# A change to a kernel

A Trainium2 kernel in raw Bass for eight cores. Each change is traced through the code before it is run; then its result is given, and at the end why.

## The inputs

From the reference program:

~~~python
kernel_name = 'mk_recurrent_d1_jaxref_1024_e7d087'
def setup_inputs(seed: int = 0):
    np.random.seed(seed)
    _w = jnp.asarray
    def _L0_attn_setup():
        import jax, jax.numpy as jnp
        import numpy as np
        B, T, V = (4, 4096, 1024)
        NB = 64
        C = 256
        key = jax.random.key(seed)
        ks = jax.random.split(key, 8)
        return {'x': jax.random.normal(ks[0], (B, T, V), dtype=jnp.float32), 'basis': jax.random.normal(ks[1], (V, 2 * NB), dtype=jnp.float32), 'q_coeffs': jax.random.normal(ks[2], (C, 2 * NB), dtype=jnp.float32) * 0.02, 'k_coeffs': jax.random.normal(ks[3], (C, 2 * NB), dtype=jnp.float32) * 0.02, 'v_coeffs': jax.random.normal(ks[4], (C, 2 * NB), dtype=jnp.float32) * 0.02, 'o_coeffs': jax.random.normal(ks[5], (C, 2 * NB), dtype=jnp.float32) * 0.02, 'decay_logit': jnp.float32(3.0), 'out_scale': jnp.float32(0.1)}
    _L0_attn_in = _L0_attn_setup()
    def _L0_ffn_setup():
        import jax, jax.numpy as jnp
        import numpy as np
        B, S, D_MODEL, D_HIDDEN = (4, 2048, 1024, 4096)
        def act_quant(x):
            scale = 127.0 / jnp.clip(jnp.max(jnp.abs(x), axis=-1, keepdims=True), 1e-05)
            return jnp.clip(jnp.round(x * scale), -128, 127) / scale
        def weight_quant(w):
            scale = 1.0 / jnp.clip(jnp.mean(jnp.abs(w)), 1e-05)
            return jnp.clip(jnp.round(w * scale), -1, 1) / scale
        def bit_linear(x, w):
            xq = x + jax.lax.stop_gradient(act_quant(x) - x)
            wq = w + jax.lax.stop_gradient(weight_quant(w) - w)
            return jnp.einsum('bsd,hd->bsh', xq, wq)
        def depthwise_conv1d(x_bcl, w, b):
            y = jax.lax.conv_general_dilated(x_bcl, w, window_strides=(1,), padding=[(1, 1)], dimension_numbers=('NCH', 'OIH', 'NCH'), feature_group_count=x_bcl.shape[1])
            return y + b[None, :, None]
        key = jax.random.key(seed)
        ks = jax.random.split(key, 5)
        lim1 = 1.0 / np.sqrt(D_MODEL)
        lim2 = 1.0 / np.sqrt(D_HIDDEN)
        limc = 1.0 / np.sqrt(3.0)
        return {'x': jax.random.normal(ks[0], (B, S, D_MODEL), dtype=jnp.float32), 'w1': jax.random.uniform(ks[1], (D_HIDDEN, D_MODEL), jnp.float32, -lim1, lim1), 'conv_w': jax.random.uniform(ks[2], (D_HIDDEN, 1, 3), jnp.float32, -limc, limc), 'conv_b': jax.random.uniform(ks[3], (D_HIDDEN,), jnp.float32, -limc, limc), 'w2': jax.random.uniform(ks[4], (D_MODEL, D_HIDDEN), jnp.float32, -lim2, lim2)}
    _L0_ffn_in = _L0_ffn_setup()
    _d = {
        "L0_attn_x": _L0_attn_in["x"],
        "L0_attn_basis": _L0_attn_in["basis"],
        "L0_attn_q_coeffs": _L0_attn_in["q_coeffs"],
        "L0_attn_k_coeffs": _L0_attn_in["k_coeffs"],
        "L0_attn_v_coeffs": _L0_attn_in["v_coeffs"],
        "L0_attn_o_coeffs": _L0_attn_in["o_coeffs"],
        "L0_attn_decay_logit": _L0_attn_in["decay_logit"],
        "L0_attn_out_scale": _L0_attn_in["out_scale"],
        "L0_ffn_w1": _L0_ffn_in["w1"],
        "L0_ffn_conv_w": _L0_ffn_in["conv_w"],
        "L0_ffn_conv_b": _L0_ffn_in["conv_b"],
        "L0_ffn_w2": _L0_ffn_in["w2"],
    }
    _x0 = _d["L0_attn_x"]
    _d["L0_attn_x"] = jax.random.normal(jax.random.fold_in(jax.random.key(seed), 1), (16, 2048, 1024), dtype=_x0.dtype)
    del _x0
    return _d
~~~

## The kernel

This version passes the check below. Parts that the changes do not touch are left out, as marked.

~~~python
import numpy as np
import concourse.bass as bass
import concourse.mybir as mybir
from concourse.bass_utils import run_bass_kernel_spmd
from contextlib import ExitStack
F32 = mybir.dt.float32
BF16 = mybir.dt.bfloat16
F16 = mybir.dt.float16
F8 = mybir.dt.float8e4
I32 = mybir.dt.int32
AF = mybir.ActivationFunctionType
ALU = mybir.AluOpType
AX = mybir.AxisListType
# ... lines 14 to 17 left out
ROWS = NB_BATCH * S_FULL
D = 1024
H = 4096
C = 256
NB = 128
GT = 256
HC = H // 128
DCK = D // 128
HSW = GT + 2
GPB = S_FULL // GT
NG = ROWS // GT
# ... lines 29 to 31 left out
MAGIC = 12582912.0
SEED = float(0x5f3759df)
W1M, SW1, W2M, SW2, LND, DCN, OSC, DVC, DLG, SIG, SE, MSUM = range(12)
VAR, RST, NWT, NMR, MX1, MD1, R1, SCL, MX2, MD2, R2 = range(12, 34, 2)
SCG = 34
# ... lines 37 to 42 left out
def host_consts():
    i = np.arange(128)
    eye = np.eye(128, dtype=np.float32)
    return dict(
        emat=np.maximum(i[:, None] - i[None, :] - 1, 0).astype(np.float32),
        mmat=(i[:, None] > i[None, :]).astype(np.float32),
        eyef=eye,
        onem=np.ones((128, 128), np.float32),
# ... lines 51 to 53 left out
def build_nc():
# ... lines 55 to 57 left out
    for name, shape in [
            ("x", [ROWS, D]), ("basis", [D, NB]), ("basisT", [NB, D]),
            ("qc", [C, NB]), ("kc", [C, NB]), ("vc", [C, NB]),
            ("oc", [C, NB]), ("w1r", [NP, 128, 2048]),
            ("w2r", [NP, 128, 2048]), ("convw", [128, HC * 3]),
            ("convb", [128, HC]), ("dlogit", [1]),
            ("oscale", [1])] + [(k, list(v.shape))
# ... lines 65 to 72 stand in the diff
        return nc.alloc_sbuf_tensor_at("sb_" + name, shape, dtype, offset=offset)
    def sbuf(name, shape, dtype):
        nonlocal top
        size = {F32: 4, I32: 4, BF16: 2, F16: 2, F8: 1}[dtype]
        for s in shape[1:]:
            size *= s
        t = at(name, shape, dtype, top)
        top += (size + 31) // 32 * 32
        return t
    w1q = sbuf("w1q", [128, HC, DCK, 128], F8)
    zone = top
    ring = [sbuf("h%d" % i, [128, HC, HSW], F16) for i in range(3)]
    slot_at = [zone + 16512 * (s // 2) + 8192 * (s % 2) for s in range(6)]
    diag_at = top
    diag = sbuf("diag", [128, HC * 3, 128], F16)
# ... lines 88 to 95 left out
    raw = [at("raw%d" % s, [128, 2048], F32, slot_at[s]) for s in range(14)]
# ... lines 97 to 99 left out
    xqb = sbuf("xqb", [128, 2, D], BF16)
    xqT_at = top
    xqT = [sbuf("xqT%d" % i, [128, DCK, GT], BF16) for i in range(2)]
    basis_f = at("basis_f", [128, DCK, NB], F32, xqT_at)
    basisT_f = at("basisT_f", [128, D], F32, xqT_at + 4096)
    xnT_at = top
    xnT = sbuf("xnT", [128, DCK, GT], BF16)
    coef_f = at("coef_f", [128, 4, 2, NB], F32, xnT_at)
    basis = sbuf("basis", [128, DCK, NB], BF16)
    basisT = sbuf("basisT", [128, D], BF16)
    eyef = sbuf("eyef", [128, 128], F32)
# ... lines 111 to 117 stand in the diff
    mqk = sbuf("mqk", [128, 128], BF16)
    convw = sbuf("convw", [128, HC * 3], F32)
    convb = sbuf("convb", [128, HC], F32)
    cols = sbuf("cols", [128, 40], F32)
    sums = sbuf("sums", [128, 2, 16], F32)
    bst = sbuf("bst", [128, 2, 2, 6], F32)
    mv = sbuf("mv", [128, 2, 2], F32)
    scolb = [sbuf("scolb%d" % i, [128, GT], F32) for i in range(2)]
# ... lines 126 to 132 stand in the diff
    vw = sbuf("vw", [128, 2, 128], BF16)
    xbd = sbuf("xbd", [128, 2, 128], BF16)
# ... lines 135 to 155 stand in the diff
    def col(i, n=1):
        return cols[:, i:i + n]
    def bf(bank):
        return bank[:, 0:512].bitcast(BF16)
    def slot_loads(s, upto):
        order = (PASS1_SLOT + [2, 3] + W2A_SLOT + W2B_SLOT)[:upto]
        return order.count(s)
    N_RE, N_W2A, N_W2B = 16, 18, 34
# ... lines 164 to 168 left out
    def sync_program(y):
        for dst, src in [
                (xin[:, :, :], din["x"][row0(0):row0(0) + GT, :].rearrange(
                    "(a p) d -> p a d", p=128))]:
            y.dma_start(out=dst, in_=src).then_inc(S["xl"], 16)
# ... lines 174 to 186 left out
        for dst, src in consts:
            y.dma_start(out=dst, in_=src,
                        allow_slow_non_contiguous=True).then_inc(S["const"], 16)
# ... lines 190 to 201 left out
        for p in range(-1, NG + 3):
            for m in range(16):
# ... lines 204 to 210 left out
                if 4 <= t < 20:
                    j = t - 4
                    if j < 2:
                        y.wait_ge(S["w1q"], j + 5)
                    else:
                        y.wait_ge(S["ws2"], j - 1)
# ... lines 217 to 219 left out
                if 20 <= t < 36:
                    j = t - 20
                    s = W2B_SLOT[j]
                    if j == 0:
                        y.wait_ge(S["w1q"], 14)
                    elif j < 3:
                        y.wait_ge(S["ws2"], 14 + j)
# ... lines 227 to 229 left out
                    y.dma_start(out=raw[s][:, :], in_=din["w2r"][j]).then_inc(
                        S["raw%d" % s], 16)
                if m in (1, 9) and 0 <= p - 3:
                    i, tl = p - 3, m // 8
                    y.wait_ge(S["fin"], 2 * i + tl + 1)
                    r = row0(i) + tl * 128
                    y.dma_start(out=out_ap[r:r + 128, :],
                                in_=g[:, :]).then_inc(S["st"], 16)
                    if 2 * i + tl + 1 < 2 * NG:
                        load_res(y, 2 * i + tl + 1)
# ... lines 240 to 267 stand in the diff
    def load_x(y, e):
        y.wait_ge(S["xn"], 4 * e)
        y.dma_start(out=xin[:, :, :],
                    in_=din["x"][row0(e):row0(e) + GT, :].rearrange(
                        "(a p) d -> p a d", p=128)).then_inc(S["xl"], 16)
    def load_res(y, k):
        r = row0(k // 2) + (k % 2) * 128
        y.dma_start(out=xres[:, :],
                    in_=din["x"][r:r + 128, :]).then_inc(S["xr"], 16)
    def tensor_program(t):
        t.wait_ge(S["const"], 16 * 16)
        for a, b, o in ((0, 1, 0), (2, 3, 128)):
            for cc in range(2):
                mm = t.matmul(out=psG[:, o:o + 128], lhsT=coef_f[:, a, cc, :],
                              rhs=coef_f[:, b, cc, :], start=(cc == 0),
                              stop=(cc == 1))
        mm.then_inc(S["pcst"], 1)
        t.wait_ge(S["cst"], 1)
        def turn(src, tl, bank, n):
            o = bf(bank)
            for dk in range(DCK):
                mm = t.transpose(out=o[:, dk * 128:(dk + 1) * 128],
                                 in_=src[:, tl, dk * 128:(dk + 1) * 128],
                                 identity=eye_b[:, :])
            mm.then_inc(S["pT"], 1)
        def f1(p, m):
            k = 16 * p + m
            if m == 0:
                t.wait_ge(S["te"], 4 * p + 4)
            if p == 0:
                t.wait_ge(S["w1q"], m + 1)
            if k >= 2:
                t.wait_ge(S["hev"], k - 1)
            for cc in range(2):
                for dk in range(DCK):
                    mm = t.matmul(out=psAB[m % 2][:, cc * 256:(cc + 1) * 256],
                                  lhsT=w1q[:, 2 * m + cc, dk, :],
                                  rhs=xqT[p % 2][:, dk, :],
                                  start=(dk == 0), stop=(dk == DCK - 1))
            mm.then_inc(S["pf1"], 1)
        def cv(i, n):
            if n == 0:
                t.wait_ge(S["rh"], i + 1)
                if i == 2:
                    t.wait_ge(S["re2"], 1)
# ... lines 313 to 319 stand in the diff
                for kk in range(3):
                    mm = t.matmul(out=psCD[n % 2][:, cc * 256:(cc + 1) * 256],
                                  lhsT=diag[:, (2 * n + cc) * 3 + kk, :],
                                  rhs=ring[i % 3][:, 2 * n + cc, kk:kk + GT],
                                  start=(kk == 0), stop=(kk == 2))
            mm.then_inc(S["pcv"], 1)
        def f2(i, k):
            tl, q = k // 8, k % 8
            if tl == 0:
                t.wait_ge(S["hq"], 8 * i + q + 1)
            if q == 0:
                t.wait_ge(S["gate"], 2 * (2 * i + tl))
            for c in range(4 * q, 4 * q + 4):
                for o, bank in ((0, psE), (512, psF)):
                    mm = t.matmul(out=bank[:, 0:512],
                                  lhsT=ring[i % 3][:, c, 1 + tl * 128:
                                                   129 + tl * 128],
                                  rhs=w2q[:, c, o:o + 512],
                                  start=(c == 0), stop=(c == HC - 1))
            mm.then_inc(S["pf2"], 1)
        def sx(i, tl):
            banks = (psH, psG) if tl else (psG, psH)
            t.wait_ge(S["sx"], 2 * (2 * i + tl))
# ... lines 343 to 354 stand in the diff
            e = p + 1
            has_e = 0 <= e < NG
            done = 4 * (p - 3)
            if m in (0, 8) and 0 <= p - 3 < NG:
                sx(p - 3, m // 8)
            if has_e and m == 1:
                t.wait_ge(S["xn"], 4 * e + 2)
# ... lines 362 to 368 stand in the diff
            if has_e and m == 2:
                t.wait_ge(S["xn"], 4 * e + 4)
                if p >= 3:
                    t.wait_ge(S["sx"], done + 2)
                turn(xnb, 0, psH, 1)
            if has_e and m == 3:
                t.wait_ge(S["te"], 4 * e + 2)
                for dk in range(DCK):
                    mm = t.matmul(out=psG[:, 0:256], lhsT=basis[:, dk, :],
# ... lines 378 to 383 stand in the diff
                t.matmul(out=psH[:, 0:16], lhsT=onem[:, :], rhs=sums[:, 1, :],
                         start=True, stop=True).then_inc(S["pm"], 1)
            if m == 4 and 0 <= p - 2 < NG:
                i = p - 2
                t.wait_ge(S["amd"], i + 1)
                if has_e:
                    t.wait_ge(S["te"], 4 * e + 2)
                elif p >= 3:
                    t.wait_ge(S["sx"], done + 2)
                o = psH[:, 0:512].bitcast(F16)
                for tl in range(2):
                    mm = t.transpose(out=o[:, tl * 128:(tl + 1) * 128],
                                     in_=am[:, tl * 128:(tl + 1) * 128],
                                     identity=eye_h[:, :])
# ... lines 398 to 433 stand in the diff
                if not fresh:
                    t.matmul(out=bank[:, 0:128], lhsT=sbf[:, :],
                             rhs=qfT[:, tl * 128:(tl + 1) * 128],
                             start=False, stop=True)
# ... lines 438 to 460 stand in the diff
                if 0 <= p < NG:
                    f1(p, m)
                u = k - 16 - LC
                if 0 <= u < 16 * NG:
                    cv(u // 16, u % 16)
                misc(p, m)
                u = k - 32 - LF
                if 0 <= u < 16 * NG:
                    f2(u // 16, u % 16)
    def vector_program(v):
        n_vs = 0
        def chain(inst):
            nonlocal n_vs
            n_vs += 1
            inst.then_inc(S["vs"], 1)
            v.wait_ge(S["vs"], n_vs)
        def ts(out, in0, s1, s2, op0, op1=None, **kw):
            if op1 is None:
                return v.tensor_scalar(out=out, in0=in0, scalar1=s1, scalar2=s2,
                                       op0=op0, **kw)
            return v.tensor_scalar(out=out, in0=in0, scalar1=s1, scalar2=s2,
                                   op0=op0, op1=op1, **kw)
        v.wait_ge(S["const"], 16 * 16)
# ... lines 484 to 490 left out
        v.tensor_copy(out=wi[:, 0:128], in_=psG[:, 128:256]).then_inc(S["cst"], 1)
        v.wait_ge(S["amsk"], 1)
        v.tensor_tensor(out=dtmask[:, :], in0=dtmask[:, :], in1=mmat[:, :],
                        op=ALU.mult).then_inc(S["cst"], 1)
        v.wait_ge(S["cst"], 2)
        def stats(e, tl):
            v.wait_ge(S["xl"], 16 * (e + 1))
            if tl == 0 and e:
                v.wait_ge(S["nwt"], e)
            for k in range(2):
                inst = v.bn_stats(out=bst[:, tl, k, :],
                                  in_=xin[:, tl, k * 512:(k + 1) * 512])
            chain(inst)
            inst = v.bn_aggr(out=mv[:, tl, :], in_=bst[:, tl, :, :])
# ... lines 505 to 510 left out
            ts(col(RST, 2).bitcast(I32), col(RST, 2).bitcast(I32), -1.0, SEED,
               ALU.mult, ALU.add).then_inc(S["bn"], 1)
        def absmax_x(e, tl):
            v.wait_ge(S["xn"], 4 * e + (1 if tl else 3))
            inst = v.reduce_max(out=col(MX1 + tl), in_=xn32[:, tl, :], axis=AX.X,
                                apply_absolute_value=True)
            if tl == 0:
                chain(inst)
# ... lines 519 to 527 stand in the diff
            chain(ts(xn32[:, tl, :], xn32[:, tl, :], col(R1 + tl), MAGIC,
                     ALU.mult, ALU.add))
            ts(xqb[:, tl, :], xn32[:, tl, :], MAGIC, None,
               ALU.subtract).then_inc(S["xq"], 1)
        def sum_w1(j):
            s = PASS1_SLOT[j]
            v.wait_ge(S["raw%d" % s], 16 * slot_loads(s, j + 1))
            v.reduce_sum(out=sums[:, 0, j:j + 1], in_=raw[s][:, :], axis=AX.X,
                         apply_absolute_value=True).then_inc(S["sum1"], 1)
        def mean_w(w, bank, k):
            v.wait_ge(S["pm"], k)
            chain(v.reduce_sum(out=col(MSUM), in_=bank[:, 0:16], axis=AX.X))
            mslot, sslot = (W2M, SW2) if w else (W1M, SW1)
            chain(ts(col(mslot), col(MSUM), 1.0 / float(D * H), 1e-5,
                     ALU.mult, ALU.max))
            inst = v.reciprocal(out=col(sslot), in_=col(mslot))
            inst.then_inc(S["w2m" if w else "w1m"], 1)
            v.wait_ge(S["w2m" if w else "w1m"], 1)
        def quant_w(w, j):
            if w == 0:
                s = j if j < 14 else j - 12
                dst = w1q[:, 2 * j:2 * j + 2, :, :].rearrange("p a b c -> p (a b c)")
# ... lines 550 to 563 stand in the diff
                v.wait_ge(S["w2q"], 16 if m else 11)
            v.wait_ge(S["pf1"], 16 * p + m + 1)
            v.tensor_tensor(
                out=ring[p % 3][:, 2 * m:2 * m + 2, 1:GT + 1],
                in0=psAB[m % 2][:, 0:512].rearrange("p (a q) -> p a q", a=2),
# ... lines 569 to 608 stand in the diff
                    out=qs[:, :, :], in0=hv,
                    in1=rb.ap().unsqueeze(1).broadcast_to([128, 4, GT]),
                    op=ALU.mult).then_inc(S["qm"], 1)
            else:
                v.wait_ge(S["qm"], 8 * i + k + 1)
                ts(hv, qs[:, :, :], MAGIC, MAGIC, ALU.add,
                   ALU.subtract).then_inc(S["hq"], 1)
        def attention_q(e):
            v.wait_ge(S["v1e"], 3 * e + 3)
            v.tensor_tensor(
                out=qfT[:, :].rearrange("p (a q) -> p a q", a=2),
                in0=psG[:, 0:256].rearrange("p (a q) -> p a q", a=2),
                in1=qrow.ap().unsqueeze(1).broadcast_to([128, 2, 128]),
                op=ALU.mult).then_inc(S["qf"], 1)
        def attention_mask(e):
# ... lines 624 to 635 stand in the diff
            if first(e) and tl == 1:
                inst = v.tensor_copy(out=s32[:, :], in_=bank[:, 128:256])
            else:
                inst = v.scalar_tensor_tensor(
                    out=s32[:, :], in0=s32[:, :], scalar=col(DCN),
                    in1=bank[:, 128:256], op0=ALU.mult, op1=ALU.add)
            inst.then_inc(S["su"], 1)
        def final(i, tl, hh):
            k = 2 * i + tl
            bank = (psG, psH)[hh ^ tl]
            gs = g[:, hh * 512:(hh + 1) * 512]
            v.wait_ge(S["gate"], 2 * k + hh + 1)
            v.wait_ge(S["ps"], 2 * k + hh + 1)
            v.tensor_tensor(out=gs, in0=gs, in1=bank[:, 0:512],
                            op=ALU.mult).then_inc(S["sx"], 1)
        def add_res(i, tl):
            k = 2 * i + tl
            v.wait_ge(S["xr"], 16 * (k + 1))
            v.wait_ge(S["sx"], 2 * k + 2)
            v.tensor_tensor(out=g[:, :], in0=g[:, :], in1=xres[:, :],
                            op=ALU.add).then_inc(S["fin"], 1)
        for p in phases:
            e = p + 1
            has_e = 0 <= e < NG
            has_a = 0 <= p + 2 < NG
            for m in range(16):
# ... lines 662 to 697 left out
                if has_e:
                    if m == 1:
                        absmax_x(e, 1)
                    if m == 2:
                        absmax_x(e, 0)
                        if p >= 0:
                            scale_col(e)
# ... lines 705 to 717 stand in the diff
                    scale_col(0)
    def scalar_program(s):
        def copy(out, in_, **kw):
            return s.activation(out=out, in_=in_, func=AF.Identity, **kw)
        s.wait_ge(S["const"], 16 * 16)
        s.activation(out=col(SIG), in_=col(DLG), func=AF.Sigmoid).then_inc(
            S["acol"], 1)
        s.wait_ge(S["acol"], 1)
        s.activation(out=col(LND), in_=col(SIG), func=AF.Ln).then_inc(S["acol"], 1)
        s.wait_ge(S["acol"], 2)
# ... lines 728 to 730 left out
        s.activation(out=dtmask[:, :], in_=dtmask[:, :], func=AF.Exp,
                     scale=col(LND)).then_inc(S["amsk"], 1)
        s.wait_ge(S["amsk"], 1)
        def norm(e, tl, b16):
            if tl == 1 and not b16:
                s.wait_ge(S["nwt"], e + 1)
                s.wait_ge(S["xl"], 16 * (e + 1))
                if e:
                    s.wait_ge(S["xq"], 2 * e)
                    s.wait_ge(S["pT"], 4 * (e - 1) + 2)
            dst = xnb if b16 else xn32
            copy(dst[:, tl, :], xin[:, tl, :], bias=col(NMR + tl),
                 scale=col(RST + tl)).then_inc(S["xn"], 1)
        def scale_w(w, j):
            if w == 0:
                sl = j if j < 14 else j - 12
                if j >= 14:
                    s.wait_ge(S["raw%d" % sl], 16 * slot_loads(sl, N_RE + j - 13))
                else:
                    s.wait_ge(S["raw%d" % sl], 16 * slot_loads(sl, N_RE))
                s.wait_ge(S["w1m"], 1)
            else:
                sl = W2B_SLOT[j]
                s.wait_ge(S["raw%d" % sl], 16 * slot_loads(sl, N_W2B + j + 1))
                s.wait_ge(S["w2m"], 1)
            copy(raw[sl][:, :], raw[sl][:, :],
                 scale=col(SW2 if w else SW1)).then_inc(
                     S["w2s" if w else "w1s"], 1)
        def sum_w2(j):
            sl = W2A_SLOT[j]
            s.wait_ge(S["raw%d" % sl], 16 * slot_loads(sl, N_W2A + j + 1))
            s.activation(out=raw[sl][:, :], in_=raw[sl][:, :], func=AF.Abs,
                         accum_out=sums[:, 1, j:j + 1]).then_inc(S["ws2"], 1)
        def silu(i, n):
            if n == 0:
                s.wait_ge(S["rh"], min(i + 2, NG))
            s.wait_ge(S["pcv"], 16 * i + n + 1)
            for cc in range(2):
                inst = s.activation(
                    out=ring[i % 3][:, 2 * n + cc, 1:GT + 1],
# ... lines 771 to 780 stand in the diff
                s.activation(out=g[:, hh * 512:(hh + 1) * 512],
                             in_=bank[:, 0:512], func=AF.Silu,
                             scale=col(SCG + 2 * (i % 2) + tl)).then_inc(
                                 S["gate"], 1)
        def turned(e, k):
            tl = 1 - k % 2
# ... lines 787 to 839 stand in the diff
        n_g = 0
        def newton(e):
            gp.wait_ge(S["bn"], e + 1)
            if e:
                gp.wait_ge(S["xn"], 4 * e)
            for _ in range(3):
                step(gp.tensor_tensor(out=col(NWT, 2), in0=col(RST, 2),
                                      in1=col(RST, 2), op=ALU.mult))
# ... lines 848 to 856 left out
            gp.tensor_scalar(out=col(NMR, 2), in0=col(NMR, 2), scalar1=-1.0,
                             scalar2=None, op0=ALU.mult).then_inc(S["nwt"], 1)
        def step(inst):
            nonlocal n_g
            n_g += 1
            inst.then_inc(S["ng"], 1)
            gp.wait_ge(S["ng"], n_g)
        def right_edge(i):
            if first(i):
                if i:
                    gp.wait_ge(S["hev"], 16 * i)
                gp.memset(ring[i % 3][:, :, GT + 1], 0.0).then_inc(S["rh"], 1)
            else:
                gp.wait_ge(S["hev"], 16 * i)
                gp.tensor_copy(out=edge[:, :] if i == 2 else
                               ring[i % 3][:, :, GT + 1],
                               in_=ring[(i - 1) % 3][:, :, 1]).then_inc(S["rh"], 1)
        def left_edge(i, b):
            cs = slice(4 * b, 4 * b + 4)
            if last(i):
                gp.memset(ring[i % 3][:, cs, 0], 0.0).then_inc(S["lh"], 1)
            else:
                gp.wait_ge(S["hev"], 16 * (i + 1) + 2 * b + 2)
                gp.tensor_copy(out=ring[i % 3][:, cs, 0],
                               in_=ring[(i + 1) % 3][:, cs, GT]).then_inc(S["lh"], 1)
        gp.wait_ge(S["cst"], 2)
        for p in phases:
            for m in range(16):
                if m == 0 and 0 <= p < NG and p != 0:
                    right_edge(p)
# ... lines 887 to 899 stand in the diff
                    newton(p + 2)
                if p == 2 and m == 8:
                    gp.wait_ge(S["w2q"], 16)
                    gp.wait_ge(S["rh"], 3)
                    gp.tensor_copy(out=ring[2][:, :, GT + 1],
# ... lines 905 to 913 left out
def kernel(L0_attn_x, L0_attn_basis, L0_attn_q_coeffs, L0_attn_k_coeffs,
# ... lines 915 to 923 left out
    com = dict(
# ... lines 925 to 930 left out
        convw=f32(f32(L0_ffn_conv_w).reshape(HC, 128, 3).transpose(
# ... lines 932 to 946 left out
    return np.concatenate(outs, axis=0)
~~~

## The check

Each version is built for the chip and then run in the instruction-level simulator with its race detector on. The run must end, and the outputs must be finite and agree with the reference within bounds. A version can fail by a data race, a semaphore race, a deadlock, NaN or inf, wrong values, a read of memory that it has not written, or a refusal by the build. The simulator fills memory that was never written with NaN and refuses most reads of bytes that still belong to an earlier tile.

## Change 1, to the kernel above

~~~diff
--- before.py
+++ after.py
@@ -65,8 +65,6 @@
                                 for k, v in host_consts().items()]:
         din[name] = nc.dram_tensor(name, shape, F32, kind="ExternalInput").ap()
     out_ap = nc.dram_tensor("out", [ROWS, D], F32, kind="ExternalOutput").ap()
-    scolD = nc.dram_tensor("scolD", [2, GT], F32, kind="Internal").ap()
-    rD = nc.dram_tensor("rD", [2, GT], F32, kind="Internal").ap()
     ctx = ExitStack()
     top = (nc.sbuf_base + 31) // 32 * 32
     def at(name, shape, dtype, offset):
@@ -111,7 +109,6 @@
     eye_b = sbuf("eye_b", [128, 128], BF16)
     eye_h = sbuf("eye_h", [128, 128], F16)
     onem = sbuf("onem", [128, 128], F32)
-    mmat = sbuf("mmat", [128, 128], F32)
     dtmask = sbuf("dtmask", [128, 128], F32)
     qrow = sbuf("qrow", [128, 128], F32)
     wi = sbuf("wi", [128, 256], BF16)
@@ -126,7 +123,11 @@
     rb = sbuf("rb", [128, GT], F32)
     edge = sbuf("edge", [128, HC], F16)
     am = sbuf("am", [128, GT], F16)
-    amt = sbuf("amt", [128, GT], F16)
+    absb = sbuf("absb", [128, 4, GT], F16)
+    acc_at = top
+    acc = sbuf("acc", [128, 4, GT], F16)
+    mmat = at("mmat", [128, 128], F32, acc_at)
+    dg = sbuf("dg", [128, 2, 128], F32)
     xbT = sbuf("xbT", [128, GT], BF16)
     qmT = sbuf("qmT", [128, GT], BF16)
     qfT = sbuf("qfT", [128, GT], BF16)
@@ -135,21 +136,22 @@
     at_sb = sbuf("at", [128, 2, 128], BF16)
     s32 = sbuf("s32", [128, 128], F32)
     sbf = sbuf("sbf", [128, 128], BF16)
-    uT = [sbuf("uT%d" % i, [128, 2, 128], BF16) for i in range(5)]
+    uT = [sbuf("uT%d" % i, [128, 2, 128], BF16) for i in range(4)]
     assert top <= nc.sbuf_usable_end, top
+    print("top",top,nc.sbuf_usable_end)
     ps = {k: ctx.enter_context(nc.psum_tensor("ps" + k, [128, 512], F32))
           for k in "ABCDEFGH"}
     psAB = [ps["A"], ps["B"]]
     psCD = [ps["C"], ps["D"]]
     psE, psF, psG, psH = ps["E"], ps["F"], ps["G"], ps["H"]
-    names = ["const", "xl", "xr", "st", "scw", "sbc", "rw", "rbc",
+    names = ["const", "xl", "xr", "st",
              "vs", "cst", "sum1", "w1m", "w1q", "w2m", "w2q", "bn", "xq",
-             "scol", "hev", "amd", "r2", "qm", "hq", "qf", "att", "su", "sx",
-             "fin", "amr",
-             "pcst", "pm", "pf1", "pcv", "pf2", "pT", "pXB", "pAM", "pV1",
-             "pV0", "pU", "ps",
-             "acol", "amsk", "w1s", "ws2", "w2s", "xn", "te", "xbe", "v1e",
-             "v0e", "ue", "sb", "sil", "gate",
+             "dgs", "hev", "amd", "dgr", "qm", "hq", "qf", "att", "su", "sx",
+             "fin", "acc",
+             "pcst", "pm", "pf1", "pcv", "pf2", "pT", "pXB", "pSB", "pAM",
+             "pRB", "pV1", "pV0", "pU", "ps",
+             "acol", "amsk", "w1s", "ws2", "w2s", "xn", "te", "xbe", "scb", "rbe",
+             "abs", "v1e", "v0e", "ue", "sb", "sil", "gate",
              "nwt", "ng", "dg", "lh", "rh", "re2"]
     names += ["raw%d" % s for s in range(14)]
     S = {n: ctx.enter_context(nc.semaphore("s_" + n)) for n in names}
@@ -240,28 +242,6 @@
                 if p == 2 and m == 10:
                     y.wait_ge(S["w2q"], 16)
                     load_res(y, 0)
-                e = p + 1
-                if 0 <= e < NG and m == (3 if p >= 0 else 15):
-                    y.wait_ge(S["scol"], e + 1)
-                    y.dma_start(out=scolD[e % 2].rearrange("(t p) -> p t", p=128),
-                                in_=col(SCL, 2),
-                                allow_slow_non_contiguous=True).then_inc(
-                                    S["scw"], 16)
-                    y.wait_ge(S["scw"], 16 * (e + 1))
-                    y.dma_start(out=scolb[e % 2][:, :],
-                                in_=scolD[e % 2].partition_broadcast(128)
-                                ).then_inc(S["sbc"], 16)
-                i = p - 2
-                if 0 <= i < NG and m == 5:
-                    y.wait_ge(S["r2"], i + 1)
-                    y.dma_start(out=rD[i % 2].rearrange("(t p) -> p t", p=128),
-                                in_=col(R2, 2),
-                                allow_slow_non_contiguous=True).then_inc(
-                                    S["rw"], 16)
-                    y.wait_ge(S["rw"], 16 * (i + 1))
-                    y.dma_start(out=rb[:, :],
-                                in_=rD[i % 2].partition_broadcast(128)
-                                ).then_inc(S["rbc"], 16)
                 if p >= 0 and m == 14 and p + 3 < NG:
                     load_x(y, p + 3)
         y.wait_ge(S["st"], 16 * 2 * NG)
@@ -313,7 +293,7 @@
             if n % 2 == 0:
                 t.wait_ge(S["lh"], 8 * i + n // 2 + 1)
             if i == 0:
-                t.wait_ge(S["dg"], 2 * n + 2)
+                t.wait_ge(S["dg"], n // 2 + 1)
             if 16 * i + n >= 2:
                 t.wait_ge(S["sil"], 16 * i + n - 1)
             for cc in range(2):
@@ -343,12 +323,11 @@
             if tl == 0:
                 t.wait_ge(S["te"], min(4 * (i + 3) + 4, 4 * NG))
             else:
-                t.wait_ge(S["ue"], min(2 * (i + 4) + 1, 2 * NG))
-                t.wait_ge(S["su"], min(2 * (i + 4) + 1, 2 * NG))
+                t.wait_ge(S["rbe"], min(i + 2, NG))
+                t.wait_ge(S["v0e"], min(2 * (i + 4) + 2, 2 * NG))
                 t.wait_ge(S["att"], min(i + 5, NG))
-                t.wait_ge(S["amr"], min(i + 2, NG))
             for hh in range(2):
-                t.matmul(out=banks[hh][:, 0:512], lhsT=uT[i % 5][:, tl, :],
+                t.matmul(out=banks[hh][:, 0:512], lhsT=uT[i % 4][:, tl, :],
                          rhs=basisT[:, hh * 512:(hh + 1) * 512],
                          start=True, stop=True).then_inc(S["ps"], 1)
         def misc(p, m):
@@ -362,7 +341,7 @@
                 if e:
                     t.wait_ge(S["te"], 4 * e)
                 if p == 0:
-                    t.wait_ge(S["w1m"], 1)
+                    t.wait_ge(S["scb"], 1)
                 if p >= 3:
                     t.wait_ge(S["sx"], done + 1)
                 turn(xnb, 1, psG, 0)
@@ -378,6 +357,11 @@
                                   rhs=xnT[:, dk, :], start=(dk == 0),
                                   stop=(dk == DCK - 1))
                 mm.then_inc(S["pXB"], 1)
+                if e:
+                    t.wait_ge(S["dgs"], e + 1)
+                    t.matmul(out=psG[:, 256:512], lhsT=onem[:, :],
+                             rhs=dg[:, :, :], start=True,
+                             stop=True).then_inc(S["pSB"], 1)
             if m == 4 and p == 1:
                 t.wait_ge(S["ws2"], 16)
                 t.wait_ge(S["te"], 4 * e + 2)
@@ -398,36 +382,42 @@
                 mm.then_inc(S["pAM"], 1)
             if has_e and m == 5:
                 t.wait_ge(S["xbe"], e + 1)
+                if e:
+                    t.wait_ge(S["scb"], e + 1)
                 t.matmul(out=psG[:, 0:256], lhsT=mqk[:, :], rhs=xbT[:, :],
                          start=True, stop=True)
                 t.matmul(out=psG[:, 256:512], lhsT=xbT[:, 128:256], rhs=wi[:, :],
                          start=True, stop=True).then_inc(S["pV1"], 1)
-            if has_e and m == 6:
+            if m == 6 and 0 <= p - 2 < NG:
+                t.wait_ge(S["dgr"], p - 1)
+                t.matmul(out=psH[:, 0:256], lhsT=onem[:, :], rhs=dg[:, :, :],
+                         start=True, stop=True).then_inc(S["pRB"], 1)
+            if has_e and m == 7:
                 t.wait_ge(S["v1e"], 3 * e + 3)
-                if p == 1:
-                    t.wait_ge(S["w2m"], 1)
-                if p >= 2:
-                    t.wait_ge(S["amr"], p - 1)
-                t.matmul(out=psH[:, 0:256], lhsT=xbT[:, 0:128], rhs=wi[:, :],
+                t.wait_ge(S["qf"], e + 1)
+                t.matmul(out=psG[:, 0:256], lhsT=xbT[:, 0:128], rhs=wi[:, :],
                          start=True, stop=True)
                 for tl in range(2):
-                    mm = t.matmul(out=psH[:, 256 + tl * 128:384 + tl * 128],
+                    mm = t.matmul(out=psG[:, 256 + tl * 128:384 + tl * 128],
                                   lhsT=xbT[:, tl * 128:(tl + 1) * 128],
                                   rhs=qmT[:, tl * 128:(tl + 1) * 128],
                                   start=True, stop=True)
                 mm.then_inc(S["pV0"], 1)
-            if has_e and m in (7, 9):
-                tl = 1 if m == 7 else 0
-                bank = psG if tl else psH
+            if has_e and m in (9, 11):
+                tl = 1 if m == 9 else 0
+                bank = psH if tl else psG
                 t.wait_ge(S["att"], e + 1)
-                t.wait_ge(S["qf"], e + 1)
                 t.wait_ge(S["v0e"], 2 * e + 2)
                 if tl == 0:
                     t.wait_ge(S["sb"], 2 * e + 1)
-                    if p >= 3:
-                        t.wait_ge(S["sx"], done + 3)
                 elif e:
                     t.wait_ge(S["sb"], 2 * e)
+                if p == 1:
+                    t.wait_ge(S["w2m"], 1)
+                if p == 2:
+                    t.wait_ge(S["rbe"], 1)
+                if p >= 3:
+                    t.wait_ge(S["sx"], done + (3 if tl else 4))
                 fresh = first(e) and tl == 1
                 mm = t.matmul(out=bank[:, 0:128], lhsT=vw[:, tl, :],
                               rhs=at_sb[:, tl, :], start=True, stop=fresh)
@@ -438,23 +428,24 @@
                 t.matmul(out=bank[:, 128:256], lhsT=xbd[:, tl, :],
                          rhs=vw[:, tl, :], start=True,
                          stop=True).then_inc(S["pU"], 1)
-            if has_e and m == 10:
+            if has_e and m == 12:
                 t.wait_ge(S["xq"], 2 * e + 1)
                 t.wait_ge(S["ue"], 2 * e + 1)
                 t.wait_ge(S["su"], 2 * e + 1)
-                if p >= 3:
-                    t.wait_ge(S["sx"], done + 4)
-                turn(xqb, 1, psG, 2)
-            if has_e and m == 11:
+                turn(xqb, 1, psH, 2)
+            if has_e and m == 13:
                 t.wait_ge(S["xq"], 2 * e + 2)
                 t.wait_ge(S["ue"], 2 * e + 2)
                 t.wait_ge(S["su"], 2 * e + 2)
-                turn(xqb, 0, psH, 3)
+                turn(xqb, 0, psG, 3)
             if p == -1 and m == 15:
                 t.wait_ge(S["sum1"], 16)
-                t.wait_ge(S["te"], 3)
+                t.wait_ge(S["te"], 4)
                 t.matmul(out=psG[:, 0:16], lhsT=onem[:, :], rhs=sums[:, 0, :],
                          start=True, stop=True).then_inc(S["pm"], 1)
+                t.wait_ge(S["dgs"], 1)
+                t.matmul(out=psG[:, 256:512], lhsT=onem[:, :], rhs=dg[:, :, :],
+                         start=True, stop=True).then_inc(S["pSB"], 1)
         for p in phases:
             for m in range(16):
                 k = 16 * p + m
@@ -519,9 +510,19 @@
                 chain(ts(col(MD1, 2), col(MX1, 2), 1e-5, 1.0 / 127.0,
                          ALU.max, ALU.mult))
                 chain(v.reciprocal(out=col(R1, 2), in_=col(MD1, 2)))
+        def spread(c):
+            return v.tensor_tensor(
+                out=dg[:, :, :],
+                in0=eyef.ap().unsqueeze(1).broadcast_to([128, 2, 128]),
+                in1=col(c, 2).unsqueeze(2).broadcast_to([128, 2, 128]),
+                op=ALU.mult)
         def scale_col(e):
-            ts(col(SCL, 2), col(MD1, 2), col(W1M), None,
-               ALU.mult).then_inc(S["scol"], 1)
+            chain(ts(col(SCL, 2), col(MD1, 2), col(W1M), None, ALU.mult))
+            if e >= 3:
+                v.wait_ge(S["pRB"], min(e - 2, NG))
+            elif e:
+                v.wait_ge(S["pSB"], e)
+            spread(SCL).then_inc(S["dgs"], 1)
         def quant_x(e, tl):
             if e:
                 v.wait_ge(S["pT"], 4 * e)
@@ -550,14 +551,24 @@
             else:
                 s = W2B_SLOT[j]
                 dst = w2q[:, 2 * j:2 * j + 2, :].rearrange("p a b -> p (a b)")
-            v.wait_ge(S["w2s" if w else "w1s"], j + 1)
+            if w == 0 and j % 2:
+                v.wait_ge(S["raw%d" % s], 16 * slot_loads(
+                    s, N_RE + j - 13 if j >= 14 else N_RE))
+                chain(ts(raw[s][:, :], raw[s][:, :], col(SW1), MAGIC,
+                         ALU.mult, ALU.add))
+                chain(ts(raw[s][:, :], raw[s][:, :], MAGIC - 1.0, MAGIC + 1.0,
+                         ALU.max, ALU.min))
+                ts(dst, raw[s][:, :], MAGIC, None, ALU.subtract,
+                   saturate=False).then_inc(S["w1q"], 1)
+                return
+            v.wait_ge(S["w2s" if w else "w1s"], j + 1 if w else j // 2 + 1)
             chain(ts(raw[s][:, :], raw[s][:, :], MAGIC, MAGIC - 1.0,
                      ALU.add, ALU.max))
             ts(dst, raw[s][:, :], MAGIC + 1.0, MAGIC, ALU.min, ALU.subtract,
                saturate=False).then_inc(S["w2q" if w else "w1q"], 1)
         def evict(p, m):
             if m == 0:
-                v.wait_ge(S["sbc"], 16 * (p + 1))
+                v.wait_ge(S["scb"], p + 1)
             if p >= 3:
                 v.wait_ge(S["pf2"], 16 * (p - 3) + 8 + m // 2 + 1)
             if p == 2 and m in (0, 7):
@@ -569,40 +580,41 @@
                 in1=scolb[p % 2].ap().unsqueeze(1).broadcast_to([128, 2, GT]),
                 op=ALU.mult).then_inc(S["hev"], 1)
         def absmax_h(i, b):
-            v.wait_ge(S["sil"], 16 * i + 2 * b + 2)
-            src = ring[i % 3][:, 4 * b:4 * b + 4, 1:GT + 1].rearrange(
-                "p c t -> p t c")
-            if b == 0 and i:
-                v.wait_ge(S["pAM"], i)
-            chain(v.tensor_reduce(out=(amt if b else am)[:, :], in_=src, axis=AX.X,
-                                  op=ALU.max, apply_absolute_value=True))
-            if b:
-                inst = v.tensor_tensor(out=am[:, :], in0=am[:, :], in1=amt[:, :],
-                                       op=ALU.max)
-                if b == 7:
-                    inst.then_inc(S["amd"], 1)
-                else:
-                    chain(inst)
+            if b == 0:
+                return
+            v.wait_ge(S["abs"], 8 * i + b + 1)
+            v.tensor_tensor(out=acc[:, :, :], in0=acc[:, :, :],
+                            in1=absb[:, :, :], op=ALU.max).then_inc(S["acc"], 1)
+            v.wait_ge(S["acc"], 7 * i + b)
+            if b == 7:
+                chain(v.tensor_tensor(out=acc[:, 0:2, :], in0=acc[:, 0:2, :],
+                                      in1=acc[:, 2:4, :], op=ALU.max))
+                if i:
+                    v.wait_ge(S["pAM"], i)
+                v.tensor_tensor(out=am[:, :], in0=acc[:, 0, :], in1=acc[:, 1, :],
+                                op=ALU.max).then_inc(S["amd"], 1)
+                v.wait_ge(S["amd"], i + 1)
         def row_scale(i):
             v.wait_ge(S["pAM"], i + 1)
-            inst = v.tensor_reduce(
+            chain(v.tensor_reduce(
                 out=col(MX2, 2),
                 in_=psH[:, 0:128].bitcast(F16).rearrange("p (a q) -> p a q", a=2),
-                axis=AX.X, op=ALU.max)
-            inst.then_inc(S["amr"], 1)
-            v.wait_ge(S["amr"], i + 1)
+                axis=AX.X, op=ALU.max))
             chain(ts(col(MD2, 2), col(MX2, 2), 1e-5, 1.0 / 127.0,
                      ALU.max, ALU.mult))
-            v.reciprocal(out=col(R2, 2), in_=col(MD2, 2)).then_inc(S["r2"], 1)
+            chain(v.reciprocal(out=col(R2, 2), in_=col(MD2, 2)))
             if i >= 2:
                 v.wait_ge(S["gate"], 4 * (i - 1))
-            chain(ts(col(SCG + 2 * (i % 2), 2), col(MD2, 2), col(W2M), None,
-                     ALU.mult))
+            ts(col(SCG + 2 * (i % 2), 2), col(MD2, 2), col(W2M), None, ALU.mult)
+            v.wait_ge(S["pSB"], min(i + 4, NG))
+            if i + 4 > NG:
+                v.wait_ge(S["pRB"], i)
+            spread(R2).then_inc(S["dgr"], 1)
         def quant_h(i, k, half):
             hv = ring[i % 3][:, 4 * k:4 * k + 4, 1:GT + 1]
             if half == 0:
                 if k == 0:
-                    v.wait_ge(S["rbc"], 16 * (i + 1))
+                    v.wait_ge(S["rbe"], i + 1)
                 if 8 * i + k:
                     v.wait_ge(S["hq"], 8 * i + k)
                 v.tensor_tensor(
@@ -624,12 +636,12 @@
             v.wait_ge(S["v0e"], 2 * e + 2)
             v.tensor_tensor(
                 out=at_sb[:, :, :],
-                in0=psH[:, 256:512].rearrange("p (a q) -> p a q", a=2),
+                in0=psG[:, 256:512].rearrange("p (a q) -> p a q", a=2),
                 in1=dtmask.ap().unsqueeze(1).broadcast_to([128, 2, 128]),
                 op=ALU.mult).then_inc(S["att"], 1)
         def state(e, tl):
             k = 2 * e + (0 if tl else 1)
-            bank = psG if tl else psH
+            bank = psH if tl else psG
             v.wait_ge(S["pU"], k + 1)
             if k:
                 v.wait_ge(S["sb"], k)
@@ -705,13 +717,14 @@
                     if m == 4:
                         quant_x(e, 1)
                     if m == 5:
+                        quant_x(e, 0)
+                    if m == 6:
                         attention_q(e)
-                    if m == 6:
-                        quant_x(e, 0)
+                    if m == 7:
                         attention_mask(e)
-                    if m == 7:
+                    if m == 9:
                         state(e, 1)
-                    if m == 9:
+                    if m == 11:
                         state(e, 0)
                 if p == -1 and m == 15:
                     mean_w(0, psG, 1)
@@ -771,10 +784,28 @@
                     in_=psCD[n % 2][:, cc * 256:(cc + 1) * 256], func=AF.Silu,
                     bias=convb[:, 2 * n + cc:2 * n + cc + 1])
             inst.then_inc(S["sil"], 1)
+        def magnitudes(i, b):
+            if b >= 2:
+                s.wait_ge(S["acc"], 7 * i + b - 1)
+            elif i:
+                s.wait_ge(S["amd"], i)
+            s.wait_ge(S["sil"], 16 * i + 2 * b + 2)
+            s.activation(out=(absb if b else acc)[:, :, :],
+                         in_=ring[i % 3][:, 4 * b:4 * b + 4, 1:GT + 1],
+                         func=AF.Abs).then_inc(S["abs"], 1)
+        def row_out(dst, src, ready, e, done):
+            s.wait_ge(S[ready], e + 1)
+            copy(dst[:, :], src).then_inc(S[done], 1)
+        def state_out(e, tl):
+            n = 2 * e + (0 if tl else 1)
+            s.wait_ge(S["su"], n + 1)
+            copy(uT[e % 4][:, tl, :],
+                 (psH if tl else psG)[:, 0:128]).then_inc(S["ue"], 1)
+            copy(sbf[:, :], s32[:, :]).then_inc(S["sb"], 1)
         def gates(i, tl):
             k = 2 * i + tl
             s.wait_ge(S["pf2"], 16 * i + 8 * tl + 8)
-            s.wait_ge(S["r2"], i + 1)
+            s.wait_ge(S["dgr"], i + 1)
             if k:
                 s.wait_ge(S["st"], 16 * k)
             for hh, bank in enumerate((psE, psF)):
@@ -787,53 +818,57 @@
             dst = xqT[e % 2] if k >= 2 else xnT
             s.wait_ge(S["pT"], 4 * e + k + 1)
             copy(dst[:, :, tl * 128:(tl + 1) * 128],
-                 bf(psH if k % 2 else psG).rearrange("p (a q) -> p a q", a=DCK)
+                 bf(psH if k in (1, 2) else psG).rearrange("p (a q) -> p a q", a=DCK)
                  ).then_inc(S["te"], 1)
         for p in phases:
             e = p + 1
             has_e = 0 <= e < NG
             for m in range(16):
                 k = 16 * p + m
-                if p == 0:
+                if p == 0 and m % 2 == 0:
                     if m == 0:
                         scale_w(0, 0)
-                    if m < 15:
-                        scale_w(0, m + 1)
+                    if m < 14:
+                        scale_w(0, m + 2)
                 if 0 <= k - 5 < 16:
                     sum_w2(k - 5)
                 if 0 <= k - 22 < 16:
                     scale_w(1, k - 22)
                 if m in (0, 8) and 0 <= p - 3 < NG:
                     gates(p - 3, m // 8)
+                if has_e and m in (10, 12):
+                    state_out(e, 1 if m == 10 else 0)
                 u = k - 16 - LC
                 if 0 <= u < 16 * NG:
                     silu(u // 16, u % 16)
+                    if u % 2:
+                        magnitudes(u // 16, u % 16 // 2)
                 if has_e:
                     if m in (1, 2):
                         turned(e, m - 1)
                     if m == 3:
                         s.wait_ge(S["pXB"], e + 1)
                         copy(xbT[:, :], psG[:, 0:256]).then_inc(S["xbe"], 1)
+                        if e:
+                            row_out(scolb[e % 2], psG[:, 256:512], "pSB", e, "scb")
                     if m == 5:
                         s.wait_ge(S["pV1"], e + 1)
                         copy(qmT[:, :], psG[:, 0:256]).then_inc(S["v1e"], 1)
                         copy(vw[:, 1, :], psG[:, 256:384]).then_inc(S["v1e"], 1)
                         copy(xbd[:, 1, :], psG[:, 384:512],
                              scale=col(DVC)).then_inc(S["v1e"], 1)
-                    if m == 6:
+                if m == 6 and 0 <= p - 2 < NG:
+                    row_out(rb, psH[:, 0:256], "pRB", p - 2, "rbe")
+                if has_e:
+                    if m == 7:
                         s.wait_ge(S["pV0"], e + 1)
-                        copy(vw[:, 0, :], psH[:, 0:128]).then_inc(S["v0e"], 1)
-                        copy(xbd[:, 0, :], psH[:, 128:256],
+                        copy(vw[:, 0, :], psG[:, 0:128]).then_inc(S["v0e"], 1)
+                        copy(xbd[:, 0, :], psG[:, 128:256],
                              scale=col(DVC)).then_inc(S["v0e"], 1)
-                    if m in (7, 9):
-                        tl = 1 if m == 7 else 0
-                        n = 2 * e + (0 if tl else 1)
-                        s.wait_ge(S["su"], n + 1)
-                        copy(uT[e % 5][:, tl, :],
-                             (psG if tl else psH)[:, 0:128]).then_inc(S["ue"], 1)
-                        copy(sbf[:, :], s32[:, :]).then_inc(S["sb"], 1)
-                    if m in (10, 11):
-                        turned(e, m - 8)
+                    if m in (12, 13):
+                        turned(e, m - 10)
+                if p == -1 and m == 15:
+                    row_out(scolb[0], psG[:, 256:512], "pSB", 0, "scb")
                 if 0 <= p + 2 < NG and 10 <= m < 14:
                     norm(p + 2, 1 - (m - 10) // 2, (m - 10) % 2 == 1)
     def gpsimd_program(gp):
@@ -887,13 +922,13 @@
                 if p == 0 and m == 12:
                     right_edge(0)
                     gp.wait_ge(S["w1q"], 9)
-                    for c in range(HC):
-                        for kk in range(3):
-                            inst = gp.tensor_scalar(
-                                out=diag[:, 3 * c + kk, :], in0=eye_h[:, :],
-                                scalar1=convw[:, 3 * c + kk:3 * c + kk + 1],
-                                scalar2=None, op0=ALU.mult)
-                        inst.then_inc(S["dg"], 1)
+                    for b in range(8):
+                        gp.tensor_tensor(
+                            out=diag[:, 12 * b:12 * b + 12, :],
+                            in0=eyef.ap().unsqueeze(1).broadcast_to([128, 12, 128]),
+                            in1=convw[:, 12 * b:12 * b + 12].unsqueeze(2
+                                ).broadcast_to([128, 12, 128]),
+                            op=ALU.mult).then_inc(S["dg"], 1)
                 if 1 <= p <= NG and m % 2 == 1:
                     left_edge(p - 1, m // 2)
                 if m == 4 and 0 <= p + 2 < NG:
~~~

### Trace

1. The diff, hunk by hunk:
 - DRAM scratch `scolD` and `rD` go, with the sync block that bounced scales through them (semaphores scol, scw, sbc, r2, rw, rbc).
 - SBUF: `mmat` moves onto `acc`; `absb`, `acc` and `dg` are added; `amt` goes; `uT` drops from five buffers to four.
 - Semaphores added: dgs, dgr, acc, pSB, pRB, scb, rbe, abs. `amr` goes.
 - `cv`: the `dg` wait becomes `n // 2 + 1`.
 - `sx`: new waits on rbe and v0e; `uT[i % 4]`.
 - `misc`: pSB matmul at m 3 into psG[256:512]; pRB matmul at m 6 into psH[0:256]; pV0 moves to m 7 on psG; state matmuls move to m 9 and 11 with banks swapped; xq transposes move to m 12 and 13.
 - Vector: `spread` writes `dg`; `scale_col`, `row_scale`, `absmax_h` and odd-j `quant_w` are rewritten; `evict` waits on scb; `quant_h` waits on rbe.
 - Scalar: `magnitudes`, `row_out`, `state_out`; scaling only of even w1 pieces.
 - GpSimd: diag is built in eight blocks.

2. Space. Added: absb 4*256*2 = 2048 bytes, acc 2048, dg 2*128*4 = 1024, together 5120. Removed: mmat 512, amt 512, one uT 512, together 1536. The growth is 3584 bytes per partition. The declarations of several tensors are left out, so the total cannot be formed; the assertion on `top` guards it.

3. Is `mmat` still whole when read? It shares bytes with `acc`. The vector engine's printed read is `in1=mmat[:, :]`, followed by cst 2. The first write of `acc` is `magnitudes(0, 0)`, after sil 2. That needs pcv, hence hev, hence evictions issued after the vector passed cst 2. The printed read is closed.

4. w1 counts. Scalar at p 0 scales j = 0, 2, then 4, 6, up to 14: eight w1s increments. Vector waits `j // 2 + 1` for even j: j 0 waits 1, j 14 waits 8. Odd j scales raw itself after the slot's load and adds MAGIC in the same operation. The counts agree.

5. Diag. Block b covers chunks 4b to 4b+3, which are columns 12b to 12b+11. `cv(0, n)` uses chunks 2n and 2n+1, in block n // 2. The wait is n // 2 + 1: n 15 waits 8, and eight increments are made. This closes.

6. Magnitudes. b 0 writes acc, b 1 to 7 write absb. Before b 2, scalar waits acc 7i+1, given by the vector's b 1 step. Before b 0 of i ≥ 1 it waits amd i, incremented by the last read of acc. Reuse of absb for b 1 of the next i is covered by the same amd through in-order waits. `abs` reaches 8i+b+1. These close.

7. psG at m 3. The tensor engine ends the basis product with `mm.then_inc(S["pXB"], 1)`. Scalar waits pXB e+1 and reads psG[:, 0:256]. The tensor then waits only dgs e+1 before writing psG[:, 256:512]. Does dgs follow the xbT copy? dgs comes from `scale_col(e)`, which depends on MD1, W1M and earlier dg use, none on xbe. So for e = 1 at p 0 nothing orders the scalar read and the tensor write of one bank. The Trainium skill's PSUM page says two engines on one bank and quadrant collide even on disjoint columns. Whether the two overlap in time depends on whether dgs arrives late, so the harm is possible rather than certain from these lines. At p -1 the pair is safe: dgs 1 follows `mean_w`, which has already read psG.

8. Reuse of `dg`, a single buffer. Its writers are `spread(SCL)` in `scale_col` and `spread(R2)` in `row_scale`. NG: ROWS comes from left-out constants, but x has 16*2048 rows over eight cores, so 4096 rows, and 4096/256 gives NG = 16.
 - e 0: no wait, dgs 1, then pSB 1 at p -1, m 15.
 - e 1 at p 0: waits pSB 1, makes dgs 2; tensor at m 3 makes pSB 2.
 - e 2 at p 1: waits pSB 2, makes dgs 3; tensor makes pSB 3.
 - e 3 at p 2: `v.wait_ge(S["pRB"], min(e - 2, NG))` asks pRB ≥ 1.

9. Who makes pRB 1? The only increment is at m 6 with `0 <= p - 2`, first at p 2, after `t.wait_ge(S["dgr"], p - 1)`, that is dgr ≥ 1. The only dgr increment is at the end of `row_scale`, so `row_scale(0)` must finish. Before its spread it runs `v.wait_ge(S["pSB"], min(i + 4, NG))`, which for i 0 asks pSB ≥ 4.

10. Who makes pSB 4? After e 0, 1, 2 the count is 3. The fourth is at m 3 of p 2, e 3, after `t.wait_ge(S["dgs"], e + 1)`, dgs ≥ 4. dgs is incremented once per `scale_col`, so the fourth is `scale_col(3)`, which is the instruction waiting for pRB 1.

11. Could a left-out call site break this? The call of `row_scale` is not printed, but the circle does not depend on its place: scale_col(3) needs pRB 1, that needs dgr 1, that needs pSB 4, that needs dgs 4, which only scale_col(3) gives. If row_scale(0) were issued first on vector, it would block on pSB 4 instead. Does a previous pRB exist at p 1? m 6 there has p - 2 = -1, so no. The highest pRB available when phase p starts is p - 2 = e - 3, one below the value asked.

12. Weighing. The psG pair of step 7 comes earlier in program order but its overlap depends on timing. The semaphore circle of steps 8 to 11 closes on every schedule, at p 2, well before any group is finished or stored. The forecast is that vector, tensor and then the others stop in phase 2 and the run does not end, with a bank conflict in psG as the lesser possibility.

Verdict before the run: it deadlocks (chance of passing: 3 in 100).

### Result

The version failed with a data race.

~~~text
PsumBankConflict: PSUM bank conflict (core 0): PE WRITE(psG) and the earlier Activation READ(psG) both use PSUM bank 6, partitions 0-31, and nothing orders them: the earlier instruction is Activation instruction #35 and engine PE is only synchronized with Activation instructions through #34.
Prior Instruction I-13551 : ACT Activation out=[dt.bfloat16@sb_xbT_101_set:[[256, 128], [1, 256]]] in=[dt.float32@psG_set:[[512, 128], [1, 256]], 0, 1, 0] func=ActivationFunctionType.Identity  update:S[s_xbe]++1
Current Instruction I-528 :  PE Matmult out=[dt.float32@psG_set+256:[[512, 128], [1, 256]]] in=[dt.float32@sb_dg_100_set:[[256, 128], [1, 256]], dt.float32@sb_onem_81_set:[[128, 128], [1, 128]]] start_tensor_calc=True stop_tensor_calc=True tile_size=(128, 128) tile_position=(0, 0)  update:S[s_pSB]++1
~~~

## Trying a fix

Step 7 found this: PE's I-528 writes psG[:, 256:512] for `pSB` unordered after Activation #35, I-13551, reads bank 6 into `xbT`; an `xbe` wait supplies the order. Steps 8 to 11's semaphore circle is also mended: `scale_col(3)` asks for `pRB` one phase early.

~~~diff
--- before.py
+++ after.py
@@ -360,4 +360,5 @@
                 if e:
                     t.wait_ge(S["dgs"], e + 1)
+                    t.wait_ge(S["xbe"], e + 1)
                     t.matmul(out=psG[:, 256:512], lhsT=onem[:, :],
                              rhs=dg[:, :, :], start=True,
@@ -519,6 +520,6 @@
         def scale_col(e):
             chain(ts(col(SCL, 2), col(MD1, 2), col(W1M), None, ALU.mult))
-            if e >= 3:
-                v.wait_ge(S["pRB"], min(e - 2, NG))
+            if e >= 4:
+                v.wait_ge(S["pRB"], e - 3)
             elif e:
                 v.wait_ge(S["pSB"], e)
~~~

The xbT copy needs only pXB, so waiting on xbe e + 1 orders both psG uses without a circle. For e = 3, pSB 3 frees `dg`; from e = 4, pRB e - 3 names the previous phase's last reader, so the uses alternate. No space changes. Left-out vector call sites for `absmax_h`, `row_scale` and `final` could still hide a deadlock or race, but a pass is more likely. Chance of passing: 77 in 100.

The patched version passed the check.

The pass confirms that the two edits together satisfy the check; no run tested either alone, and the patched version was not run on a chip. The `xbe` wait cures the race by ordering the pSB matmul after the scalar read. It gives up the overlap of that matmul with the `xbT` copy. The `pRB` edit removes a circle that is shown by arithmetic alone, since the failing run never reached p 2. Each `dg` reader is still awaited.

## Why change 1 failed

The rule is that accesses of two engines to one PSUM bank and the same 32-partition quadrant need an order even at disjoint columns. The message reports such a pair: a read of columns 0 to 255 and a write from column 256. Before the change nothing wrote the upper half of `psG` between the basis matmuls and m 5, where `t.wait_ge(S["xbe"], e + 1)` already stood.

On a chip, the Trainium skill's PSUM page reports `PSUM_COLLISION`, status 1004 and wrong read data if the accesses coincide. Whether they do depends on when dgs arrives.

The trace in hindsight. Step 7 found exactly the reported pair, then called its harm "possible rather than certain", and step 12 ranked it second on that ground. It was assumed that the engines must overlap in time for a failure. The check's race detector needs only the missing order. The race sits at p 0 and the circle at p 2, so the race is met first.

Step 7's reason for p -1 covers only the vector's `mean_w` read. The scalar `xbT` read is closed there by the `xbe` wait at m 5, ahead of the m 15 matmul.

Steps 8 to 11 recount correctly, but the failing run did not reach the circle. The patched version does not have it: `if e >= 4:` with `e - 3` lets e 3 wait for pSB 3, and e 4 asks for pRB 1, made at p 2.

To carry over. When a matmul is added to another column range of a PSUM bank, check that it is ordered against every read and write of that bank and quadrant by another engine, both those before it and those after it, whichever columns they touch. Rank an unordered pair by where it occurs in the program, not by how likely the two are to overlap.
